# A change to a kernel

A Trainium2 kernel in Tile for eight cores. Each change is traced through the code before it is run; then its result is given, and at the end why.

## The inputs

From the reference program:

~~~python
kernel_name = 'mk_xattn_ffn_d1_seqx_r4_3d2392'
~~~

The reference program's inputs, by name, type and shape, before any split over the cores:

~~~text
x: bfloat16 [32, 128, 1024]
ctx_4096: bfloat16 [32, 128, 1024]
L0_xattn_Wq: bfloat16 [512, 128]
L0_xattn_Wkv: bfloat16 [1024, 128]
L0_xattn_Wout: bfloat16 [128, 512]
L0_xattn_b_out: bfloat16 [128]
L0_xattn_g: bfloat16 [1, 128, 1]
L0_ffn_A: bfloat16 [64, 16, 1024]
L0_ffn_B: bfloat16 [64, 1024, 16]
L0_ffn_Wr: bfloat16 [64, 1024]
~~~

## The kernel

This version passes the check below. Lines that stand in the diff are not repeated here, as marked.

~~~python
import ml_dtypes
import numpy as np
from concourse import mybir
from concourse.libnrt import PhysicalAddress, get_dma_mask_from_physical, logical_to_physical_core_id
BF = mybir.dt.bfloat16
F32 = mybir.dt.float32
ALU = mybir.AluOpType
# ... lines 8 to 14 stand in the diff
def input_shard_spec():
    core = ("core_a", "core_b", "hbm")
    return {"x": (core, None, None), "ctx_4096": (core, None, None)}
def const_table():
    p = np.arange(128)
    ident = np.eye(128)
    mean = np.full((128, 128), 1.0 / 128)
    eb = np.zeros((128, 4, 32))
    e2 = np.zeros((128, 4, 128))
    for i in range(4):
        for m in range(32):
            eb[:, i, m] = (m % 8) == 2 * i + p // 64
# ... lines 27 to 36 stand in the diff
    def __init__(self, eng, dur, fn, deps, prio):
        self.eng, self.dur, self.fn, self.deps, self.prio = eng, dur, fn, [d for d in deps if d is not None], prio
        self.alloc, self.free = [], []
        self.start = self.end = None
class Slot:
    def __init__(self, tag):
        self.tag, self.users, self.index = tag, [], None
class Plan:
    LAT = 0.12
    SLACK = 0.2
    def __init__(self):
        self.ops, self.bufs, self.base = [], {}, 0.0
    def op(self, eng, dur, fn, deps=(), new=(), use=(), ready=0.0, prio=None):
        o = Op(eng, dur, fn, deps, prio)
        o.ready = ready
        o.batch = self.base
        o.alloc = list(new)
        for s in list(new) + list(use):
            s.users.append(o)
        self.ops.append(o)
        return o
    def schedule(self):
        rank, tail = {}, {}
        for o in self.ops:
            rank[o] = max([o.ready] + [rank[d] + d.dur + self.LAT for d in o.deps])
        for o in reversed(self.ops):
            tail[o] = o.dur + self.LAT + max(tail.get(o, 0.0), 0.0)
            for d in o.deps:
                tail[d] = max(tail.get(d, 0.0), tail[o])
        for n, o in enumerate(self.ops):
            if o.prio is None:
                o.prio = o.batch + (rank[o] if MODE else -tail[o])
        busy = {}
        free = {t: [(0.0, i) for i in range(n)] for t, n in self.bufs.items()}
        left = {id(s): len(s.users) for o in self.ops for s in o.alloc}
        owner = {o: [] for o in self.ops}
        for o in self.ops:
            for s in o.alloc:
                for u in s.users:
                    owner[u].append(s)
        wait, order = list(self.ops), []
        while wait:
            found = []
            for o in wait:
                if any(d.end is None for d in o.deps) or any(s.index is None and s not in o.alloc for s in owner[o]):
                    continue
                t = max([o.ready, busy.get(o.eng, 0.0)] + [d.end + (self.LAT if d.eng is not o.eng else 0.0) for d in o.deps])
                need = {}
                for s in o.alloc:
                    need[s.tag] = need.get(s.tag, 0) + 1
                ok = True
                for tag, n in need.items():
                    if len(free[tag]) < n:
                        ok = False
                        break
                    t = max(t, sorted(free[tag])[n - 1][0])
                if not ok:
                    continue
                found.append((t, o))
            assert found, "no operation can run"
            first = min(t for t, _ in found)
            t, o = min(((t, o) for t, o in found if t <= first + self.SLACK), key=lambda f: (f[1].prio, f[0]))
            o.start, o.end = t, t + o.dur
            busy[o.eng] = o.end
            for s in o.alloc:
                free[s.tag].sort()
                s.index = free[s.tag].pop(0)[1]
            for s in owner[o]:
                left[id(s)] -= 1
                if left[id(s)] == 0:
                    free[s.tag].append((max(u.end for u in s.users) + self.LAT, s.index))
            wait.remove(o)
            order.append(o)
        return order
class Kernel:
    def __init__(self, tc, ins, outs, wp, pp):
        self.tc, self.nc, self.ins, self.out = tc, tc.nc, ins, outs[0]
        self.wp, self.pp = wp, pp
        self.plan = Plan()
        self.buf = {}
    def pool(self, tag, n, shape, dtype):
        self.plan.bufs[tag] = n
        self.buf[tag] = [self.wp.tile(shape, dtype, name=f"{tag}{i}") for i in range(n)]
    def bank(self, tag, n, cols):
        self.plan.bufs[tag] = n
        self.buf[tag] = [self.pp.tile([128, cols], F32, name=f"{tag}{i}") for i in range(n)]
    def at(self, slot):
        return self.buf[slot.tag][slot.index]
    def bf(self, slot):
        t = self.at(slot)
        return t[:].bitcast(BF)
    def load(self):
# ... lines 129 to 140 stand in the diff
        x, c = ins["x"], ins["ctx_4096"]
# ... lines 142 to 209 stand in the diff
        for t in self.buf["cT"]:
            self.nc.gpsimd.memset(t[:, :, 128:129], 1.0)
        self.bank("mm", 3, 1024)
        self.bank("sm", 2, 512)
# ... lines 214 to 225 stand in the diff
            for i in range(4):
                nc.tensor.matmul(at(q)[:, i * n:(i + 1) * n], self.wkT[:, i * 128:(i + 1) * 128], self.csub[:].rearrange("p b n -> p (b n)"), start=True, stop=True)
        def red():
            nc.vector.tensor_reduce(out=self.rm[:], in_=at(q)[:].rearrange("p (m n) -> p m n", n=NSUB), axis=AX.X, op=ALU.max)
# ... lines 230 to 262 stand in the diff
                    nc.tensor.matmul(
                        at(m)[:, 512 * e + 128 * i:512 * e + 128 * i + 128], self.wv_n[64 * e:64 * e + 64, i, :], self.woT[64 * e:64 * e + 64, i, :], start=True, stop=True
                    )
        def ev():
            nc.scalar.activation(self.u[:].rearrange("p i e o -> p e i o"), at(m)[:].rearrange("p (e i o) -> p e i o", e=2, i=4), ACT.Copy, scale=0.125)
        def bias():
# ... lines 269 to 317 stand in the diff
        def stats(j):
            nc.vector.bn_stats(out=at(st)[:, 6 * j:6 * j + 6], in_=src()[:, 512 * j:512 * j + 512])
            if j:
                nc.vector.bn_aggr(out=at(mv)[:, 0:2], in_=at(st)[:].rearrange("p (j s) -> p j s", j=2))
        def rstd():
            rs = at(mv)[:, 2:3]
            nc.scalar.activation(rs, at(mv)[:, 1:2], ACT.Ln, bias=self.eps[:])
            nc.scalar.activation(rs, rs, ACT.Exp, scale=-0.5)
        a = P.op(DVE, 0.6, lambda: stats(0), deps, new=[st], use=use, ready=ready)
        b = P.op(DVE, 0.68, lambda: stats(1), [a], new=[mv], use=[st] + use)
        c = P.op(AE, 0.33, rstd, [b], use=[mv])
        return P.op(
            DVE, 0.46,
            lambda: nc.vector.tensor_scalar(out=dst()[:], in0=src()[:], scalar1=at(mv)[:, 0:1], scalar2=at(mv)[:, 2:3], op0=ALU.subtract, op1=ALU.mult),
            [c], use=[mv] + use, new=[dst.slot],
        )
    def ref(self, slot):
        f = lambda: self.at(slot)
        f.slot = slot
        return f
# ... lines 338 to 349 stand in the diff
            def mm():
                for e in range(2):
                    t = 2 * j + e
# ... lines 353 to 359 stand in the diff
        ns = []
        def ppiece(h):
            m = Slot("sm")
            def mm(e):
                i = 2 * h + e
                for t in range(8):
                    nc.tensor.matmul(at(m)[:, 256 * e:256 * e + 129], at(kT)[:, t, i * 128:(i + 1) * 128], at(cT)[:, t, 0:129], start=(t == 0), stop=(t == 7))
            def nrm():
                pp = at(m)[:].rearrange("p (e o) -> p e o", e=2)
# ... lines 369 to 376 stand in the diff
        w = Slot("sm")
        def trp():
            for i in range(4):
                nc.tensor.transpose(bf(w)[:, i * 128:(i + 1) * 128], at(pn)[:, i, :], self.ident)
        o = P.op(PE, 0.25, trp, ns, new=[w, pT], use=[pn])
        self.pT = pT
        self.d_pT = P.op(DVE, 0.35, lambda: nc.vector.tensor_copy(at(pT)[:].rearrange("p h d -> p (h d)"), bf(w)[:, 0:512]), [o], use=[w, pT])
# ... lines 384 to 397 stand in the diff
        s = Slot("sm")
        def sums():
            for i in range(4):
                for g in range(4):
                    nc.tensor.matmul(
                        at(s)[32 * g:32 * g + 32, 0:256], self.eb[:, i, :], at(eq)[:, i, 256 * g:256 * g + 256], start=(i == 0), stop=(i == 3), tile_position=(0, 32 * g)
                    )
# ... lines 405 to 411 stand in the diff
            m = [Slot("mm"), Slot("mm")]
            def mm():
                for e in range(2):
                    for g in range(4):
                        nc.tensor.matmul(
                            at(m[g // 2])[:, 512 * (g % 2) + 256 * e:512 * (g % 2) + 256 * e + 256], self.e2[32 * g:32 * g + 8, 2 * h + e, :], at(rq)[32 * g:32 * g + 8, :],
                            start=True, stop=True, tile_position=(32 * g, 0),
                        )
            def mul(g):
                sl = (slice(None), slice(2 * h, 2 * h + 2), slice(512 * g, 512 * g + 512))
                nc.vector.tensor_tensor(
# ... lines 423 to 429 stand in the diff
            spread(h)
# ... lines 431 to 437 stand in the diff
                for e in range(2):
                    nc.tensor.matmul(at(w)[64 * e:64 * e + 64, i * 128:(i + 1) * 128], at(pT)[:, 2 * i + e, :], self.u[:, i, e, :], start=True, stop=True)
        a = P.op(PE, 0.47, tmm, [d_pT, self.d_u], new=[w, tT], use=[pT])
        t = P.op(AE, 0.48, lambda: nc.scalar.activation(at(tT)[:].rearrange("p i o -> p (i o)"), at(w)[:], ACT.Copy), [a], use=[w, tT])
        def omm():
# ... lines 443 to 460 stand in the diff
        xn, s, xT, c, m, gt, hg, s2, hT, m2 = (Slot(t) for t in ("xn", "sm", "xT", "sm", "mm", "gt", "hg", "sm", "hT", "mm"))
        d_xn = self.norm(self.ref(x2), self.ref(xn), [self.d_x2], [x2])
# ... lines 463 to 481 stand in the diff
            nc.vector.max(out=part(0, 8), in_=pc())
            nc.vector.tensor_scalar(out=part(16, 17), in0=part(0, 1), scalar1=-1.0, scalar2=None, op0=ALU.mult)
            nc.vector.match_replace(out=part(32, 96), in_to_replace=part(0, 8), in_values=pc(), imm_value=-1e30)
        def top2():
            nc.vector.max(out=part(8, 16), in_=part(32, 96))
            nc.vector.match_replace(out=part(96, 160), in_to_replace=part(8, 16), in_values=part(32, 96), imm_value=-1e30)
        def gates():
            nc.vector.scalar_tensor_tensor(out=part(224, 288), in0=part(96, 160), scalar=-1e30, in1=part(160, 224), op0=ALU.is_equal, op1=ALU.mult, accum_out=part(17, 18))
            nc.vector.reciprocal(part(18, 19), part(17, 18))
            nc.vector.tensor_scalar(out=part(224, 288), in0=part(224, 288), scalar1=part(18, 19), scalar2=2.0, op0=ALU.mult, op1=ALU.mult)
        g1 = P.op(DVE, 0.45, top1, [o_c], use=[c, gt])
        ex = P.op(AE, 0.22, lambda: nc.scalar.activation(part(160, 224), pc(), ACT.Exp, bias=part(16, 17)), [g1], use=[c, gt])
        g2 = P.op(DVE, 0.35, top2, [g1], use=[gt])
        g3 = P.op(DVE, 0.5, gates, [g2, ex], use=[gt])
        def gate():
            nc.vector.tensor_tensor(
                out=at(hg)[:].rearrange("p (k r) -> p k r", r=16), in0=at(m)[:].rearrange("p (k r) -> p k r", r=16),
# ... lines 499 to 518 stand in the diff
            self.attn_k(b)
            self.attn_q(b)
            if b == 0:
                self.prep_u()
                self.prep_ffn()
            self.attn_o(b)
            self.ffn(b)
        order = P.schedule()
        return order
def kernel(tc, ins, outs):
    nc = tc.nc
    out = outs[0]
    with tc.sbuf_pool(name="wp", bufs=1) as wp, tc.psum_pool(name="pp", bufs=1) as pp:
        k = Kernel(tc, ins, outs, wp, pp)
        every = nc.dram_tensor("every", [NB, 7, 128, D], BF)
        k.load()
        k.tables()
        mine = k.x
        with tc.collective(replica_groups=[list(range(8))], shared_outs=[every[:]], sems=NB) as cc:
            with tc.manual_schedule(engines={PE, AE, DVE, POOL}):
                for o in k.trace():
                    o.fn()
            for arm in tc.SwitchCoreId([ET.Pool], n=128):
                r, me = arm.logical % 8, arm.pa.phys
                for b in range(NB):
                    if r == 0:
                        if b == 0:
                            cc.wait_entry_barrier(synchronizes=[every[:]])
                        n = sum(bin(get_dma_mask_from_physical(logical_to_physical_core_id(arm.logical + q), me)).count("1") for q in range(1, 8))
                        cc.wait_inc(cc.sems[b], n, acquire=[every[b]])
                        continue
                    t = PhysicalAddress.from_phys(logical_to_physical_core_id(arm.logical - r), node_id=arm.node_id_4)
                    cc.remote_dma(every[b, r - 1], mine[b][:], remote_sem=cc.sems[b], pid=t.pnc, routing_id=t.rid, dma_engine_mask=get_dma_mask_from_physical(me, t.phys))
            for arm in tc.SwitchCoreId([ET.SP], n=128):
                if arm.logical % 8 == 0:
                    for b in range(NB):
                        nc.sync.dma_start(out=out[b, :, :], in_=mine[b][:])
                        nc.sync.dma_start(out=out[NB + b::NB, :, :], in_=every[b])
~~~

## The check

Each version is built for the chip and then run in the instruction-level simulator with its race detector on. The run must end, and the outputs must be finite and agree with the reference within bounds. A version can fail by a data race, a semaphore race, a deadlock, NaN or inf, wrong values, a read of memory that it has not written, or a refusal by the build. The simulator fills memory that was never written with NaN and refuses most reads of bytes that still belong to an earlier tile. Tile gives a tile its slot at its first write; tiles of one tag take their slots in the order in which the code first writes them, while other ready work may be reordered; a deadlock over slots is found when the kernel is built. The race detector takes semaphore waits and drains, with what follows from them, as order. Queue order serves between TensorE's matmuls and transposes, except in the row-tile case below; on another engine it does not order a compute instruction's write after an earlier compute instruction's read, whatever the distance. It also counts as data races, when nothing orders them, two engines on one PSUM bank and 32-partition quadrant, reads included; two matmuls from different row tiles of one tiling mode into one bank and quadrant; and two Pool instructions in which different Q7 cores both read or both write the same 16 partitions, the cores being counted from each operand's start partition. A wait on an engine's compute instruction covers its earlier compute instructions. Most reads of SBUF or PSUM bytes last written under another tensor's name are refused, padding included.

## Change 1, to the kernel above

~~~diff
--- before.py
+++ after.py
@@ -8,7 +8,7 @@
 AX = mybir.AxisListType
 ACT = mybir.ActivationFunctionType
 ET = mybir.EngineType
-PE, AE, DVE, POOL = ET.PE, ET.Activation, ET.DVE, ET.Pool
+PE, AE, DVE, POOL, SP = ET.PE, ET.Activation, ET.DVE, ET.Pool, ET.SP
 NB = 4
 D = 1024
 NSUB = 32
@@ -27,10 +27,9 @@
         for r in range(128):
             if r % 32 < 8:
                 e2[r, i, :] = (r % 32) == 2 * i + p // 64
-    half = np.zeros((128, 128))
-    half[0, :] = -0.5
-    half[1, :] = 0.5
-    return np.concatenate([ident, mean, eb.reshape(128, 128), e2.reshape(128, 512), half], axis=1).astype(ml_dtypes.bfloat16)
+    row0 = np.zeros((128, 128))
+    row0[::32, :] = 1.0
+    return np.concatenate([ident, mean, eb.reshape(128, 128), e2.reshape(128, 512), row0], axis=1).astype(ml_dtypes.bfloat16)
 MODE = 0
 PERIOD = 12.0
 class Op:
@@ -129,12 +128,11 @@
         nc, wp, ins = self.nc, self.wp, self.ins
         table = nc.inline_tensor(const_table())
         cst = wp.tile([128, 1024], BF, name="cst")
-        self.cst = cst
         self.ident = cst[:, 0:128]
         self.mean = cst[:, 128:256]
         self.eb = cst[:, 256:384].rearrange("p (i m) -> p i m", i=4)
         self.e2 = cst[:, 384:896].rearrange("p (i m) -> p i m", i=4)
-        self.half = cst[:, 896:1024]
+        self.row0 = cst[:, 896:1024]
         self.eps = wp.tile([128, 1], F32, name="eps")
         nc.vector.memset(self.eps[:], 1e-5)
         nc.scalar.preload_act_table_set("natural_log_exp_and_others")
@@ -142,68 +140,70 @@
         self.x = [wp.tile([128, D], BF, name=f"x{b}") for b in range(NB)]
         self.c = [wp.tile([128, D], BF, name=f"c{b}") for b in range(NB)]
         wkv = ins["L0_xattn_Wkv"]
-        self.wk_n = wp.tile([128, 4, 128], BF, name="wk_n")
+        self.wkT = wp.tile([128, 512], BF, name="wkT")
+        self.wqT = wp.tile([128, 512], BF, name="wqT")
+        self.woT = wp.tile([128, 4, 128], BF, name="woT")
+        self.wrT = wp.tile([128, 8, 64], BF, name="wrT")
+        self.aT = wp.tile([128, 8, D], BF, name="aT")
+        self.bw = wp.tile([128, 64, 128], BF, name="bw")
         self.wv_n = wp.tile([128, 4, 128], BF, name="wv_n")
-        self.wq_n = wp.tile([128, 4, 128], BF, name="wq_n")
-        self.wo_n = wp.tile([128, 512], BF, name="wo_n")
-        self.wr_n = wp.tile([64, D], BF, name="wr_n")
         self.csub = wp.tile([128, NB, NSUB], BF, name="csub")
         self.bg = wp.tile([128, 2], BF, name="bg")
-        self.an = [wp.tile([128, D], BF, name=f"an{t}") for t in range(8)]
-        self.bn = [wp.tile([128, 8, 8, 16], BF, name=f"bn{t}") for t in range(8)]
-        a = ins["L0_ffn_A"][:, :, :].rearrange("(t k) r d -> t (k r) d", t=8)
+        self.bn = wp.tile([128, 64, 8, 16], BF, name="bn")
+        self.bl = wp.tile([128, 8, D], BF, name="bl")
+        self.cR = [wp.tile([128, 8, 128], BF, name=f"cR{b}") for b in range(NB)]
         bsrc = ins["L0_ffn_B"][:, :, :].rearrange("k (h l) r -> h k (l r)", l=8)
-        nc.sync.dma_start(out=self.wk_n[:], in_=wkv[0:512, :].rearrange("(i p) c -> p i c", p=128))
-        nc.scalar.dma_start(out=cst[:], in_=table[:])
-        nc.sync.dma_start(out=self.x[0][:], in_=x[0, :, :])
-        nc.scalar.dma_start(out=self.wq_n[:], in_=ins["L0_xattn_Wq"][:, :].rearrange("(i p) c -> p i c", p=128))
+        flip = nc.sync.dma_start_transpose
+        flip(out=self.wkT[:], in_=wkv[0:512, :])
+        nc.scalar.dma_start(out=self.x[0][:], in_=x[0, :, :])
         nc.sync.dma_start(out=self.csub[:], in_=c[:, :, 0:NSUB].rearrange("b p n -> p b n"))
-        nc.sync.dma_start(out=self.c[0][:], in_=c[0, :, :])
+        flip(out=self.wqT[:], in_=ins["L0_xattn_Wq"][:, :])
+        nc.scalar.dma_start(out=self.c[0][:], in_=c[0, :, :])
+        nc.sync.dma_start(out=cst[:], in_=table[:])
+        flip(out=self.cR[0][:], in_=c[0, :, :])
         nc.sync.dma_start(out=self.x[1][:], in_=x[1, :, :])
         nc.sync.dma_start(out=self.c[1][:], in_=c[1, :, :])
+        flip(out=self.woT[:], in_=ins["L0_xattn_Wout"][:, :])
         nc.sync.dma_start(out=self.wv_n[:], in_=wkv[512:1024, :].rearrange("(i p) c -> p i c", p=128))
-        nc.sync.dma_start(out=self.wo_n[:], in_=ins["L0_xattn_Wout"][:, :])
         nc.sync.dma_start(out=self.bg[:, 0:1], in_=ins["L0_xattn_b_out"][:].unsqueeze(1))
         nc.sync.dma_start(out=self.bg[:, 1:2], in_=ins["L0_xattn_g"][0, :, :])
-        nc.sync.dma_start(out=self.wr_n[:], in_=ins["L0_ffn_Wr"][:, :])
-        for t in range(4):
-            nc.sync.dma_start(out=self.an[t][:], in_=a[t])
-            nc.sync.dma_start(out=self.bn[t][:].rearrange("p k l r -> p k (l r)"), in_=bsrc[:, 8 * t:8 * t + 8, :])
+        bn = self.bn[:].rearrange("p k l r -> p k (l r)")
+        nc.sync.dma_start(out=bn[:, 0:32, :], in_=bsrc[:, 0:32, :])
+        flip(out=self.cR[1][:], in_=c[1, :, :])
+        flip(out=self.wrT[:], in_=ins["L0_ffn_Wr"][:, :])
+        nc.sync.dma_start(out=bn[:, 32:64, :], in_=bsrc[:, 32:64, :])
         nc.sync.dma_start(out=self.c[2][:], in_=c[2, :, :])
         nc.sync.dma_start(out=self.x[2][:], in_=x[2, :, :])
-        for t in range(4, 8):
-            nc.sync.dma_start(out=self.an[t][:], in_=a[t])
-            nc.sync.dma_start(out=self.bn[t][:].rearrange("p k l r -> p k (l r)"), in_=bsrc[:, 8 * t:8 * t + 8, :])
+        flip(out=self.cR[2][:], in_=c[2, :, :])
+        flip(out=self.aT[:], in_=ins["L0_ffn_A"][:, :, :].rearrange("k r d -> (k r) d"))
         nc.sync.dma_start(out=self.c[3][:], in_=c[3, :, :])
         nc.sync.dma_start(out=self.x[3][:], in_=x[3, :, :])
-        self.t_wk, self.t_cst, self.t_x0, self.t_wq, self.t_c0 = 3.0, 3.2, 4.0, 4.5, 5.6
-        self.t_in = [5.6, 7.2, 15.5, 22.0]
-        self.t_wo = 8.6
-        self.t_a = [10.0 + 1.5 * t + (1.5 if t >= 4 else 0.0) for t in range(8)]
+        flip(out=self.cR[3][:], in_=c[3, :, :])
+        self.t_wk, self.t_wq, self.t_x0, self.t_c0, self.t_cst = 3.0, 6.0, 3.0, 4.5, 6.5
+        self.t_x, self.t_c = [3.0, 9.0, 22.0, 33.0], [4.5, 9.7, 22.0, 33.0]
+        self.t_cR = [8.5, 18.0, 25.0, 36.0]
+        self.t_wo, self.t_b, self.t_a, self.t_wr = 11.0, [18.0, 24.0], 33.0, 20.0
     def tables(self):
         wp = self.wp
-        self.wkT = wp.tile([128, 512], BF, name="wkT")
-        self.wqT = wp.tile([128, 512], BF, name="wqT")
         self.nshift = wp.tile([128, 1], F32, name="nshift")
         self.u = wp.tile([128, 4, 2, 128], BF, name="u")
-        self.woT = wp.tile([128, 4, 128], BF, name="woT")
         self.wos = wp.tile([128, 4], F32, name="wos")
         self.bc = wp.tile([128, 1], F32, name="bc")
         self.g = wp.tile([128, 1], F32, name="g")
         self.gb = wp.tile([128, 1], F32, name="gb")
-        self.wrT = wp.tile([128, 8, 64], BF, name="wrT")
-        self.aT = wp.tile([128, 8, D], BF, name="aT")
-        self.bw = wp.tile([128, 8, D], BF, name="bw")
         self.rm = wp.tile([128, 16], F32, name="rm")
         self.mx = wp.tile([128, 2], BF, name="mx")
         self.mn = wp.tile([128, 1], F32, name="mn")
         self.m2 = wp.tile([2, 1], BF, name="m2")
+        self.half = wp.tile([2, 128], BF, name="half")
+        self.nc.vector.memset(self.half[:], 0.5)
+        self.nc.vector.memset(self.half[0:1, :], -0.5)
         for tag, n, shape, dt in (
             ("cT", 2, [128, 8, 132], BF), ("kT", 2, [128, 8, 512], BF), ("xl", 2, [128, D], BF), ("eq", 2, [128, 4, D], BF),
-            ("qn", 2, [128, 4, D], BF), ("sq", 1, [128, D], BF), ("y", 2, [128, D], BF), ("lv", 1, [128, D], F32), ("rs", 1, [128, D], BF),
+            ("qn", 2, [128, 4, D], BF), ("sq", 1, [128, D], BF), ("y", 2, [128, D], BF), ("lv", 1, [128, 256], F32), ("rs", 1, [128, 256], BF),
             ("z", 1, [128, D], BF), ("x2", 2, [128, D], BF), ("xn", 1, [128, D], BF), ("xT", 2, [128, 8, 128], BF), ("hg", 1, [128, D], BF),
             ("hT", 1, [128, 8, 128], BF), ("pn", 2, [128, 4, 128], BF), ("pT", 2, [128, 8, 64], BF), ("tT", 2, [128, 4, 128], BF),
-            ("ls", 1, [128, 256], F32), ("rq", 2, [128, 256], BF), ("bl", 2, [128, 8, 128], BF), ("st", 4, [128, 12], F32), ("mv", 4, [128, 4], F32),
+            ("ls", 1, [128, 256], F32), ("rq", 2, [128, 256], BF), ("st", 4, [128, 12], F32), ("mv", 4, [128, 4], F32),
             ("rk", 2, [128, 4], F32), ("gt", 2, [128, 304], F32),
         ):
             self.pool(tag, n, shape, dt)
@@ -214,12 +214,6 @@
     def prep_k(self):
         nc, P = self.nc, self.plan
         at, bf = self.at, self.bf
-        s = Slot("sm")
-        def tr():
-            for i in range(4):
-                nc.tensor.transpose(bf(s)[:, i * 128:(i + 1) * 128], self.wk_n[:, i, :], self.ident)
-        a = P.op(PE, 0.45, tr, new=[s], ready=self.t_cst)
-        self.d_wk = P.op(DVE, 0.35, lambda: nc.vector.tensor_copy(self.wkT[:], bf(s)[:, 0:512]), [a], use=[s])
         q = Slot("sm")
         n = NB * NSUB
         def mm():
@@ -230,33 +224,21 @@
             nc.vector.tensor_reduce(out=self.mx[:, 0:1], in_=self.rm[:], axis=AX.X, op=ALU.max)
             nc.vector.tensor_reduce(out=self.mn[:], in_=self.rm[:], axis=AX.X, op=ALU.min)
             nc.vector.tensor_scalar(out=self.mx[:, 1:2], in0=self.mn[:], scalar1=-1.0, scalar2=None, op0=ALU.mult)
-        b = P.op(PE, 0.45, mm, [self.d_wk], new=[q], ready=5.0)
+        b = P.op(PE, 0.45, mm, new=[q], ready=self.t_wk + 0.5)
         c = P.op(DVE, 0.85, red, [b], use=[q])
         t = Slot("sm")
-        d = P.op(PE, 0.1, lambda: nc.tensor.transpose(bf(t)[0:2, 0:128], self.mx[:], self.ident), [c], new=[t])
+        d = P.op(PE, 0.1, lambda: nc.tensor.transpose(bf(t)[0:2, 0:128], self.mx[:], self.ident), [c], new=[t], ready=self.t_cst)
         e = P.op(DVE, 0.15, lambda: nc.vector.tensor_reduce(out=self.m2[:], in_=bf(t)[0:2, 0:128], axis=AX.X, op=ALU.max), [d], use=[t])
         v = Slot("sm")
-        f = P.op(PE, 0.06, lambda: nc.tensor.matmul(at(v)[:, 0:1], self.half[0:2, :], self.m2[:], start=True, stop=True), [e], new=[v])
+        f = P.op(PE, 0.06, lambda: nc.tensor.matmul(at(v)[:, 0:1], self.half[:], self.m2[:], start=True, stop=True), [e], new=[v])
         self.d_sh = P.op(DVE, 0.1, lambda: nc.vector.tensor_copy(self.nshift[:], at(v)[:, 0:1]), [f], use=[v])
-    def prep_q(self):
-        nc, P, bf = self.nc, self.plan, self.bf
-        s = Slot("sm")
-        def tr():
-            for i in range(4):
-                nc.tensor.transpose(bf(s)[:, i * 128:(i + 1) * 128], self.wq_n[:, i, :], self.ident)
-        a = P.op(PE, 0.45, tr, new=[s], ready=self.t_wq)
-        self.d_wq = P.op(DVE, 0.35, lambda: nc.vector.tensor_copy(self.wqT[:], bf(s)[:, 0:512]), [a], use=[s])
     def prep_u(self):
-        nc, P, at, bf = self.nc, self.plan, self.at, self.bf
-        s, m, w = Slot("sm"), Slot("mm"), Slot("sm")
-        def tr():
-            for i in range(4):
-                nc.tensor.transpose(bf(s)[:, i * 128:(i + 1) * 128], self.wo_n[:, i * 128:(i + 1) * 128], self.ident)
+        nc, P, at = self.nc, self.plan, self.at
+        m, w = Slot("mm"), Slot("sm")
         def centre():
-            ps = bf(s)[:, 0:512].rearrange("p (i o) -> p i o", i=4)
-            nc.vector.tensor_reduce(out=self.wos[:], in_=ps, axis=AX.X, op=ALU.add)
+            nc.vector.tensor_reduce(out=self.wos[:], in_=self.woT[:], axis=AX.X, op=ALU.add)
             nc.vector.tensor_scalar(out=self.wos[:], in0=self.wos[:], scalar1=1.0 / 128, scalar2=None, op0=ALU.mult)
-            nc.vector.tensor_tensor(out=self.woT[:], in0=ps, in1=self.wos[:].unsqueeze(2).to_broadcast([128, 4, 128]), op=ALU.subtract)
+            nc.vector.tensor_tensor(out=self.woT[:], in0=self.woT[:], in1=self.wos[:].unsqueeze(2).to_broadcast([128, 4, 128]), op=ALU.subtract)
         def mm():
             for i in range(4):
                 for e in range(2):
@@ -269,49 +251,24 @@
             nc.vector.tensor_tensor(out=self.bc[:], in0=self.bg[:, 0:1], in1=at(w)[:, 0:1], op=ALU.subtract)
             nc.vector.tensor_copy(self.g[:], self.bg[:, 1:2])
             nc.vector.tensor_tensor(out=self.gb[:], in0=self.bc[:], in1=self.g[:], op=ALU.mult)
-        a = P.op(PE, 0.3, tr, new=[s], ready=self.t_wo)
-        b = P.op(DVE, 1.2, centre, [a], use=[s])
+        b = P.op(DVE, 1.2, centre, ready=self.t_wo)
         c = P.op(PE, 0.4, mm, [b], new=[m])
         self.d_u = P.op(AE, 0.95, ev, [c], use=[m])
         f = P.op(PE, 0.06, lambda: nc.tensor.matmul(at(w)[:, 0:1], self.mean, self.bg[:, 0:1], start=True, stop=True), new=[w], ready=self.t_wo + 0.5)
         self.d_b = P.op(DVE, 0.2, bias, [f], use=[w])
     def prep_ffn(self):
-        nc, P, bf = self.nc, self.plan, self.bf
-        s = Slot("sm")
-        def trr():
-            for d in range(8):
-                nc.tensor.transpose(bf(s)[:, d * 64:(d + 1) * 64], self.wr_n[:, d * 128:(d + 1) * 128], self.ident[0:64, 0:64])
-        a = P.op(PE, 0.4, trr, new=[s], ready=self.t_a[0] - 1.0)
-        self.d_wr = P.op(DVE, 0.35, lambda: nc.vector.tensor_copy(self.wrT[:], bf(s)[:, 0:512].rearrange("p (d k) -> p d k", d=8)), [a], use=[s])
-        self.d_a, self.d_bw = [], []
-        def one_a(h):
-            m = Slot("mm")
-            def tr(e):
-                t = 2 * h + e
-                for d in range(8):
-                    nc.tensor.transpose(bf(m)[:, 1024 * e + d * 128:1024 * e + (d + 1) * 128], self.an[t][:, d * 128:(d + 1) * 128], self.ident)
-            def ev(e):
-                t = 2 * h + e
-                nc.vector.tensor_copy(self.aT[:, :, t * 128:(t + 1) * 128], bf(m)[:, 1024 * e:1024 * e + 1024].rearrange("p (d k) -> p d k", d=8))
-            o0 = P.op(PE, 0.5, lambda: tr(0), new=[m], ready=self.t_a[2 * h])
-            o1 = P.op(PE, 0.5, lambda: tr(1), use=[m], deps=[o0], ready=self.t_a[2 * h + 1])
-            self.d_a.append(P.op(DVE, 0.6, lambda: ev(0), [o0], use=[m]))
-            self.d_a.append(P.op(DVE, 0.6, lambda: ev(1), [o1], use=[m]))
-        def one_b(t):
-            l, s = Slot("bl"), Slot("sm")
-            r = P.op(POOL, 0.98, lambda: nc.gpsimd.tensor_copy(at(l)[:].rearrange("p l (k r) -> p l k r", r=16), self.bn[t][:].rearrange("p k l r -> p l k r")), new=[l], ready=self.t_a[t] + 0.7)
-            def tr():
-                for i in range(8):
-                    nc.tensor.transpose(bf(s)[:, i * 128:(i + 1) * 128], at(l)[:, i, :], self.ident)
-            def ev():
-                nc.scalar.activation(self.bw[:, t, :].rearrange("p (h l) -> p h l", l=8), bf(s).rearrange("p (l h) -> p h l", l=8), ACT.Copy)
-            o = P.op(PE, 0.5, tr, [r], new=[s], use=[l])
-            self.d_bw.append(P.op(AE, 0.9, ev, [o], use=[s]))
-        at = self.at
-        for h in range(4):
-            one_a(h)
-            one_b(2 * h)
-            one_b(2 * h + 1)
+        nc, P = self.nc, self.plan
+        self.d_bw = []
+        def reorder(q):
+            k = slice(16 * q, 16 * q + 16)
+            nc.gpsimd.tensor_copy(self.bl[:, :, 256 * q:256 * q + 256].rearrange("p l (k r) -> p l k r", r=16), self.bn[:, k, :, :].rearrange("p k l r -> p l k r"))
+        def flip(h):
+            nc.sync.dma_start_transpose(out=self.bw[:, 32 * h:32 * h + 32, :], in_=self.bl[:, 4 * h:4 * h + 4, :].rearrange("p l k -> p (l k)"))
+        for q in range(4):
+            last = P.op(POOL, 1.95, lambda q=q: reorder(q), ready=self.t_b[q // 2])
+        for h in range(2):
+            last = P.op(SP, 5.5, lambda h=h: flip(h), [last])
+            self.d_bw.append(last)
     def norm(self, src, dst, deps, use, ready=0.0):
         nc, P, at = self.nc, self.plan, self.at
         st, mv = Slot("st"), Slot("mv")
@@ -338,12 +295,8 @@
     def attn_k(self, b):
         nc, P, at, bf = self.nc, self.plan, self.at, self.bf
         c = self.c[b]
-        s, cT, kT, pn, rk, pT = Slot("sm"), Slot("cT"), Slot("kT"), Slot("pn"), Slot("rk"), Slot("pT")
-        def tr():
-            for t in range(8):
-                nc.tensor.transpose(bf(s)[:, t * 128:(t + 1) * 128], c[:, t * 128:(t + 1) * 128], self.ident)
-        a = P.op(PE, 0.47, tr, new=[s, cT], ready=self.t_in[b])
-        ct = P.op(DVE, 0.6, lambda: nc.vector.tensor_copy(at(cT)[:, :, 0:128], bf(s).rearrange("p (t n) -> p t n", t=8)), [a], use=[s, cT])
+        cT, kT, pn, rk, pT = Slot("cT"), Slot("kT"), Slot("pn"), Slot("rk"), Slot("pT")
+        ct = P.op(POOL, 0.98, lambda: nc.gpsimd.tensor_copy(at(cT)[:, :, 0:128], self.cR[b][:]), new=[cT], ready=self.t_cR[b])
         ks = []
         def kpiece(j):
             m = Slot("mm")
@@ -353,7 +306,7 @@
                     nc.tensor.matmul(at(m)[:, 512 * e:512 * e + 512], c[:, t * 128:(t + 1) * 128], self.wkT[:], start=True, stop=True)
             def ex():
                 nc.scalar.activation(at(kT)[:, 2 * j:2 * j + 2, :], at(m)[:].rearrange("p (e n) -> p e n", e=2), ACT.Exp, bias=self.nshift[:])
-            o = P.op(PE, 0.44, mm, [self.d_wk], new=[m] if j else [m, kT], ready=self.t_in[b])
+            o = P.op(PE, 0.53, mm, new=[m] if j else [m, kT], ready=self.t_c[b])
             ks.append(P.op(AE, 1.0, ex, [o, self.d_sh], use=[m, kT]))
         for j in range(4):
             kpiece(j)
@@ -369,8 +322,8 @@
                 r = at(rk)[:, 2 * h:2 * h + 2]
                 nc.vector.reciprocal(r, pp[:, :, 128:129].rearrange("p e o -> p (e o)"))
                 nc.vector.tensor_tensor(out=at(pn)[:, 2 * h:2 * h + 2, :], in0=pp[:, :, 0:128], in1=r.unsqueeze(2).to_broadcast([128, 2, 128]), op=ALU.mult)
-            o0 = P.op(PE, 0.47, lambda: mm(0), ks + [ct], new=[m] if h else [m, pn, rk], use=[kT, cT])
-            o1 = P.op(PE, 0.47, lambda: mm(1), [o0], use=[m, kT, cT])
+            o0 = P.op(PE, 0.54, lambda: mm(0), ks + [ct], new=[m] if h else [m, pn, rk], use=[kT, cT])
+            o1 = P.op(PE, 0.54, lambda: mm(1), [o0], use=[m, kT, cT])
             ns.append(P.op(DVE, 0.5, nrm, [o1], use=[m, pn, rk]))
         for h in range(2):
             ppiece(h)
@@ -384,14 +337,14 @@
     def attn_q(self, b):
         nc, P, at, bf = self.nc, self.plan, self.at, self.bf
         xl, eq, ls, rq, qn = Slot("xl"), Slot("eq"), Slot("ls"), Slot("rq"), Slot("qn")
-        d_xl = self.norm(lambda: self.x[b], self.ref(xl), [], [], ready=self.t_x0 if b == 0 else self.t_in[b])
+        d_xl = self.norm(lambda: self.x[b], self.ref(xl), [], [], ready=self.t_x[b])
         qs = []
         def qpiece(i):
             m = Slot("mm")
             def mm():
                 for e in range(2):
                     nc.tensor.matmul(at(m)[:, 512 * e:512 * e + 512], self.wqT[:, i * 128:(i + 1) * 128], at(xl)[:, 512 * e:512 * e + 512], start=True, stop=True)
-            o = P.op(PE, 0.44, mm, [self.d_wq, d_xl], new=[m] if i else [m, eq], use=[xl])
+            o = P.op(PE, 0.53, mm, [d_xl], new=[m] if i else [m, eq], use=[xl], ready=self.t_wq)
             qs.append(P.op(AE, 0.9, lambda: nc.scalar.activation(at(eq)[:, i, :], at(m)[:], ACT.Exp), [o], use=[m, eq]))
         for i in range(4):
             qpiece(i)
@@ -405,7 +358,7 @@
         def recip():
             nc.scalar.activation(at(ls)[:], at(s)[:, 0:256], ACT.Ln)
             nc.scalar.activation(at(rq)[:], at(ls)[:], ACT.Exp, scale=-1.0)
-        o = P.op(PE, 0.5, sums, qs, new=[s, ls, rq], use=[eq])
+        o = P.op(PE, 0.55, sums, qs, new=[s, ls, rq], use=[eq])
         r = P.op(AE, 0.6, recip, [o], use=[s, ls, rq])
         self.qn, self.d_qn = qn, []
         def spread(h):
@@ -423,7 +376,7 @@
                     out=at(qn)[sl].rearrange("p e (g n) -> p g e n", g=2), in0=at(eq)[sl].rearrange("p e (g n) -> p g e n", g=2),
                     in1=at(m[g])[:].rearrange("p (g e n) -> p g e n", g=2, e=2), op=ALU.mult,
                 )
-            o = P.op(PE, 0.24, mm, [r], new=m if h else m + [qn], use=[rq])
+            o = P.op(PE, 0.27, mm, [r], new=m if h else m + [qn], use=[rq])
             for g in range(2):
                 self.d_qn.append(P.op(DVE, 1.14, lambda g=g: mul(g), [o], use=[m[g], eq, qn]))
         for h in range(2):
@@ -431,7 +384,7 @@
     def attn_o(self, b):
         nc, P, at = self.nc, self.plan, self.at
         pT, qn, d_pT, d_qn = self.pT, self.qn, self.d_pT, self.d_qn
-        w, tT, m, v = Slot("sm"), Slot("tT"), Slot("mm"), Slot("mm")
+        w, tT, m, v, vs = Slot("sm"), Slot("tT"), Slot("mm"), Slot("sm"), [Slot("mm"), Slot("mm")]
         sq, y, lv, rs, z, x2 = (Slot(t) for t in ("sq", "y", "lv", "rs", "z", "x2"))
         def tmm():
             for i in range(4):
@@ -443,18 +396,32 @@
             for i in range(4):
                 for e in range(2):
                     nc.tensor.matmul(at(m)[:, 512 * e:512 * e + 512], at(tT)[:, i, :], at(qn)[:, i, 512 * e:512 * e + 512], start=(i == 0), stop=(i == 3))
-        o = P.op(PE, 1.75, omm, [t] + d_qn, new=[m, sq, y], use=[tT, qn])
+        o = P.op(PE, 2.12, omm, [t] + d_qn, new=[m, sq, y], use=[tT, qn])
         s = P.op(AE, 1.0, lambda: nc.scalar.activation(at(sq)[:], at(m)[:], ACT.Square, bias=self.bc[:]), [o, self.d_b], use=[m, sq])
         yy = P.op(AE, 1.1, lambda: nc.scalar.activation(at(y)[:], at(m)[:], ACT.Identity, bias=self.gb[:], scale=self.g[:]), [o, self.d_b], use=[m, y])
         def vmm():
-            for e in range(2):
-                nc.tensor.matmul(at(v)[:, 512 * e:512 * e + 512], self.mean, at(sq)[:, 512 * e:512 * e + 512], start=True, stop=True)
-        vm = P.op(PE, 0.44, vmm, [s], new=[v, lv, rs], use=[sq])
-        l = P.op(AE, 1.0, lambda: nc.scalar.activation(at(lv)[:], at(v)[:], ACT.Ln, bias=self.eps[:]), [vm], use=[v, lv])
-        r = P.op(AE, 0.95, lambda: nc.scalar.activation(at(rs)[:], at(lv)[:], ACT.Exp, scale=-0.5), [l], use=[lv, rs])
-        zz = P.op(DVE, 0.6, lambda: nc.vector.tensor_tensor(out=at(z)[:], in0=at(y)[:], in1=at(rs)[:], op=ALU.mult), [r, yy], use=[y, rs], new=[z])
+            for g in range(4):
+                nc.tensor.matmul(at(v)[32 * g:32 * g + 32, 0:256], self.mean[:, 0:32], at(sq)[:, 256 * g:256 * g + 256], start=True, stop=True, tile_position=(0, 32 * g))
+        def rstd():
+            nc.scalar.activation(at(lv)[:], at(v)[:, 0:256], ACT.Ln, bias=self.eps[:])
+            nc.scalar.activation(at(rs)[:], at(lv)[:], ACT.Exp, scale=-0.5)
+        def spread():
+            for g in range(4):
+                nc.tensor.matmul(
+                    at(vs[g // 2])[:, 512 * (g % 2):512 * (g % 2) + 256], self.row0[32 * g:32 * g + 8, :], at(rs)[32 * g:32 * g + 8, :], start=True, stop=True, tile_position=(32 * g, 0)
+                )
+        def mul(g):
+            sl = slice(512 * g, 512 * g + 512)
+            nc.vector.tensor_tensor(
+                out=at(z)[:, sl].rearrange("p (g n) -> p g n", g=2), in0=at(y)[:, sl].rearrange("p (g n) -> p g n", g=2),
+                in1=at(vs[g])[:].rearrange("p (g n) -> p g n", g=2)[:, :, 0:256], op=ALU.mult,
+            )
+        vm = P.op(PE, 0.15, vmm, [s], new=[v, lv, rs], use=[sq])
+        r = P.op(AE, 0.6, rstd, [vm], use=[v, lv, rs])
+        sp = P.op(PE, 0.15, spread, [r], new=vs + [z], use=[rs])
+        zz = [P.op(DVE, 0.6, lambda g=g: mul(g), [sp, yy], use=[y, vs[g], z]) for g in range(2)]
         self.x2 = x2
-        self.d_x2 = P.op(DVE, 0.6, lambda: nc.vector.tensor_tensor(out=at(x2)[:], in0=at(z)[:], in1=self.x[b][:], op=ALU.add), [zz], use=[z], new=[x2])
+        self.d_x2 = P.op(DVE, 0.6, lambda: nc.vector.tensor_tensor(out=at(x2)[:], in0=at(z)[:], in1=self.x[b][:], op=ALU.add), zz, use=[z], new=[x2])
     def ffn(self, b):
         nc, P, at, bf = self.nc, self.plan, self.at, self.bf
         x2, res = self.x2, self.x[b]
@@ -463,19 +430,19 @@
         def tr(src, dst):
             for t in range(8):
                 nc.tensor.transpose(bf(dst)[:, t * 128:(t + 1) * 128], at(src)[:, t * 128:(t + 1) * 128], self.ident)
-        a = P.op(PE, 0.47, lambda: tr(xn, s), [d_xn], new=[s, xT], use=[xn])
+        a = P.op(PE, 0.54, lambda: tr(xn, s), [d_xn], new=[s, xT], use=[xn])
         e = P.op(AE, 0.9, lambda: nc.scalar.activation(at(xT)[:].rearrange("p t n -> p (t n)"), bf(s), ACT.Copy), [a], use=[s, xT])
         def scores():
             for d in range(8):
                 nc.tensor.matmul(at(c)[:, 0:64], at(xT)[:, d, :], self.wrT[:, d, :], start=(d == 0), stop=(d == 7))
-        o_c = P.op(PE, 0.3, scores, [e, self.d_wr], new=[c, gt], use=[xT])
+        o_c = P.op(PE, 0.3, scores, [e], new=[c, gt], use=[xT])
         def mmh(q):
             for d in range(2 * q, 2 * q + 2):
                 for e in range(2):
                     nc.tensor.matmul(at(m)[:, 512 * e:512 * e + 512], at(xT)[:, d, :], self.aT[:, d, 512 * e:512 * e + 512], start=(d == 0), stop=(d == 7))
         prev = None
         for q in range(4):
-            prev = P.op(PE, 0.88, lambda q=q: mmh(q), [e, prev] + (self.d_a if q == 0 else []), new=[] if q else [m, hg], use=[xT] + ([m] if q else []))
+            prev = P.op(PE, 1.06, lambda q=q: mmh(q), [e, prev], ready=self.t_a, new=[] if q else [m, hg], use=[xT] + ([m] if q else []))
         pc = lambda: at(c)[:, 0:64]
         part = lambda lo, hi: at(gt)[:, lo:hi]
         def top1():
@@ -499,20 +466,22 @@
                 in1=part(224, 288).unsqueeze(2).to_broadcast([128, 64, 16]), op=ALU.mult,
             )
         h = P.op(DVE, 1.14, gate, [prev, g3], use=[m, gt, hg])
-        a = P.op(PE, 0.47, lambda: tr(hg, s2), [h], new=[s2, hT], use=[hg])
+        a = P.op(PE, 0.54, lambda: tr(hg, s2), [h], new=[s2, hT], use=[hg])
         e = P.op(AE, 0.9, lambda: nc.scalar.activation(at(hT)[:].rearrange("p t n -> p (t n)"), bf(s2), ACT.Copy), [a], use=[s2, hT])
+        bw = self.bw[:].rearrange("p (l t) h -> p l t h", t=8)
         def mmo(q):
             for t in range(2 * q, 2 * q + 2):
                 for e in range(2):
-                    nc.tensor.matmul(at(m2)[:, 512 * e:512 * e + 512], at(hT)[:, t, :], self.bw[:, t, 512 * e:512 * e + 512], start=(t == 0), stop=(t == 7))
+                    nc.tensor.matmul(at(m2)[:, 512 * e:512 * e + 512], at(hT)[:, t, :], bw[:, 4 * e:4 * e + 4, t, :], start=(t == 0), stop=(t == 7))
         prev = None
         for q in range(4):
-            prev = P.op(PE, 0.88, lambda q=q: mmo(q), [e, prev] + (self.d_bw if q == 0 else []), new=[] if q else [m2], use=[hT] + ([m2] if q else []))
-        P.op(DVE, 1.14, lambda: nc.vector.tensor_tensor(out=res[:], in0=at(m2)[:], in1=at(x2)[:], op=ALU.add), [prev], use=[m2, x2])
+            prev = P.op(PE, 1.06, lambda q=q: mmo(q), [e, prev] + (self.d_bw if q == 0 else []), new=[] if q else [m2], use=[hT] + ([m2] if q else []))
+        P.op(DVE, 1.14, lambda: nc.vector.tensor_tensor(
+                out=res[:].rearrange("p (h l) -> p h l", l=8), in0=at(m2)[:].rearrange("p (l h) -> p h l", l=8), in1=at(x2)[:].rearrange("p (h l) -> p h l", l=8), op=ALU.add
+            ), [prev], use=[m2, x2])
     def trace(self):
         P = self.plan
         self.prep_k()
-        self.prep_q()
         x2 = None
         for b in range(NB):
             P.base = PERIOD * b
~~~

### Trace

1. The hunks in order.
- Constants: `SP` gets a name, and table columns 896:1024 become `row0`, with ones on rows 0, 32, 64 and 96.
- `load`: `wkT`, `wqT`, `woT`, `wrT`, `aT` and `cR[b]` are filled by `dma_start_transpose` on SP. `bn` is one tile and `bl` is a plain tile.
- `tables`: `half` is a [2,128] tile with two memsets; `lv` and `rs` shrink to 256 columns; `bw` moves to `load` as [128,64,128].
- `prep_k`, `prep_u`, `prep_ffn`: PE transposes go. Pool reorders `bn` into `bl`, and two SP transposes fill `bw`.
- `attn_k`: Pool copies `cR` into `cT`.
- `attn_q`: readiness times and durations, and the dependency on `d_wq` goes.
- `attn_o`: the variance moves to an `sm` bank with column tiles, then is spread into two `mm` slots.
- `ffn`: the moving operand and the final add follow the new `bw` layout.

2. Space. The fixed tiles come to about 97600 B per partition, the `tables` tiles about 2600 B, and the pools about 92600 B (`kT`, `eq` and `qn` are 16384 each). The total is near 193000 B, or 188 KiB, under the roughly 208 KiB usable. PSUM stays at 3×2 + 2 = 8 banks.

3. Layout of the transposed loads. Formerly `wk_n[p,i,c]` was `wkv[128i+p,c]`, and its transpose put it at `wkT[c,128i+p]`. A transpose of `wkv[0:512,:]` ([512,128]) into [128,512] gives the same; `wqT` is alike. `cR[b]` has out [128,8,128] from [128,1024]: taking the blocked meaning, element [p,t,n] is `c[n,128t+p]`, which the old eight transposes gave. `woT` has 4 blocks, `wrT` 8 blocks of 64 rows, and `aT` 8 blocks of 1024 rows, each matching its old readers. All dtypes are 2-byte, row counts 64, 128, 512 and 1024 are multiples of 16, and destinations are SBUF. The blocked 3-D form of the call is not printed, so its acceptance rests on the builder.

4. Can two transposing streams be in flight at once? The Trainium skill's DMA page says two streams of transposes silently corrupt each other. Every transpose here, the late `nc.sync.dma_start_transpose(out=self.bw...` included, is issued from SP. The scalar queue carries only plain copies, so there is a single stream.

5. Transposes beside remote traffic. The sends are `cc.remote_dma(every[b, r - 1], mine[b][:]...)`. All go toward the core with r == 0 and land in DRAM, so data writes alone form no cycle of cores. Tile serializes transposes against remote sends. Could that serialization lock? The `bw` flips wait only on Pool reorders and input loads, and the sends stand later in the code, so no flip waits on a send. How the entry barrier signals is not printed; this stays a residual risk.

6. `bw` by hand. `bn[h,k,l,r]` holds B[k, 8h+l, r]. `reorder(0)` writes `bl[:, :, 0:256]` from k 0..15; `reorder(2)` writes columns 512:768 from k 32..47; `reorder(3)` writes 768:1024 from k 48..63. Both operands are four-dimensional, partition included. `flip(0)` reads l 0..3, all 1024 columns, as [128,4096]; block i = 8l+t puts `bw[p,8l+t,h] = bl[h,l,128t+p]`. `flip(1)` fills blocks 32..63. The plan gives the first flip only `[last]`, but Pool runs the four in order, and Tile tracks the reads of `bl` itself. SP is absent from `engines={PE, AE, DVE, POOL}`, which leaves SP's order to the scheduler; its semaphores are still Tile's.

7. Consumer of `bw`. `bw[:, 4 * e:4 * e + 4, t, :]` is [128,4,128], 512 columns, into one bank of `m2`. Column 128l+h then holds output 8h+l. The final add reads `"p (l h) -> p h l"` from PSUM and `"p (h l) -> p h l"` for `x2` and `res`, which matches. It has one PSUM input.

8. `half`. All of [2,128] is set to 0.5, then row 0 to -0.5; both memsets run on DVE in code order, with Tile tracking the overlap. `m2` holds max and -min, so the product is -(max+min)/2, as before. K is 2 on both operands, starting at partition 0.

9. `vmm`. For g = 0, 1, 3: lhsT `self.mean[:, 0:32]`, rhs `sq[:, 256g:256g+256]`, out partitions 32g..32g+31, columns 0:256, tile (0,32g). This is four column tiles in distinct quadrants of one bank. The Trainium skill's PSUM page allows different column tiles in one bank. All 128 partitions of 0:256 are written, so `rstd` reads no stale bytes.

10. `spread` in `attn_o`. Row tiles (32g,0): g=0 goes to `vs[0]` bank 0, g=1 to `vs[0]` bank 1, g=2 and 3 to the two banks of `vs[1]`. Do two row tiles share a bank? No: `512 * (g % 2)` with `g // 2` gives four banks. Reuse of a bank by another row tile lies behind the DVE or ACT read that released the slot. `row0[32g:32g+8]` has one row of ones and seven zero rows, so each output row equals `rs[32g]`, and `rs` is written on all partitions.

11. `mul(g)`: y columns 512g + 256g' + n meet `vs[g]` section g', columns 0:256, which is group 2g+g'. The unwritten 256:512 of each bank is excluded by `[:, :, 0:256]`. While DVE reads `vs[0]`, PE may still write `vs[1]`, which is other banks.

12. Can the planner stall on `mm`? `sp` needs two slots together. Holders: `qpiece`, `attn_q`'s spread, `prep_u`'s `m` and the FFN's `m2` release with no further allocation; `kpiece` waits for `d_sh`, which needs `sm` slots; `omm`'s m goes after `s` and `yy`, which need only `d_b`; the FFN's `m` needs an `sm` for `c`, and every `sm` holder releases without asking for `mm`. `z` frees after `d_x2`, which needs one of two `x2`, freed by the FFN. No cycle appears, and the emitted order is topological.

13. `cT`. Pool writes columns 0:128 and earlier memset column 128; both operands start at partition 0, so cores match. Neither touches PSUM. The `woT` centring writes in place over identical addresses, ordered after its DMA.

14. Removed dependencies `d_wk`, `d_wq`, `d_wr` and `d_a` served the plan; the real RAW waits on DMA-filled tiles come from Tile. No printed line still reads `t_in`, `wk_n`, `an` or `cst` by attribute.

15. Weighing: nothing traced fails. The riskiest new access is the set of SP transposes, above all SBUF to SBUF into `bw`; the index identity of steps 6 and 7 closes its values and the single SP stream closes corruption. What remains is builder acceptance of those transposes and their meeting with the collective. The forecast is a pass.

Verdict before the run: it passes the check (chance of passing: 71 in 100).

### Result

The version read memory that it had not written, or went out of bounds.

~~~text
concourse.bass_interp.WorkerFailure: Worker process crashed during simulation: 1 (exit code 1), 2 (exit code 1), 3 (exit code 1), 4 (exit code 1), 5 (exit code 1), 6 (exit code 1), 7 (exit code 1), 8 (exit code 1)
Worker 1 raised RuntimeError: Attempt to read data for sbuf tensor bl_123 (id: 26) accessed memory that's partially uninitialized
(The other workers' errors are in this exception's `raised`, and on stderr.)
~~~

## Trying a fix

A read of `bl` met bytes not yet written; its only readers are the flips. The loop over `reorder(q)` overwrites `last`, so `flip(0)` depends on q=3 alone. `schedule` does not keep creation order, which only breaks ties: with MODE 0 the priority is `-tail`, and q=3, which feeds the flips, has the longest tail. At 24.0 it beats q=2 and ends at 25.95. Then q=2 can start at 25.95 and `flip(0)` at 26.07, within SLACK 0.2, and the longer tail wins again. The flip is emitted before `reorder(2)`, with columns 512:768 unwritten. Tile takes dependencies from emission order, so it cannot restore that write. The repair must give the first flip all four reorders; chaining them would add constraints that nothing needs. The second flip inherits them. No other printed loop drops a needed producer.

~~~diff
--- before.py
+++ after.py
@@ -265,9 +265,8 @@
         def flip(h):
             nc.sync.dma_start_transpose(out=self.bw[:, 32 * h:32 * h + 32, :], in_=self.bl[:, 4 * h:4 * h + 4, :].rearrange("p l k -> p (l k)"))
-        for q in range(4):
-            last = P.op(POOL, 1.95, lambda q=q: reorder(q), ready=self.t_b[q // 2])
+        deps = [P.op(POOL, 1.95, lambda q=q: reorder(q), ready=self.t_b[q // 2]) for q in range(4)]
         for h in range(2):
-            last = P.op(SP, 5.5, lambda h=h: flip(h), [last])
-            self.d_bw.append(last)
+            deps = [P.op(SP, 5.5, lambda h=h: flip(h), deps)]
+            self.d_bw += deps
     def norm(self, src, dst, deps, use, ready=0.0):
         nc, P, at = self.nc, self.plan, self.at
~~~

Both flips are now emitted after all four reorders, whose column ranges cover 0:1024 for every l, so Tile sees complete writes before each read. No slot, tile or byte is added, and neither the reorders nor the flips hold slots, so no slot cycle arises. The planned order moves a little. The first fault may have hidden wrong values from the SBUF transposes into `bw`, or a conflict with the collective; index arithmetic supports the former, so a pass is likely. Chance of passing: 84 in 100.

The patched version failed with a data race.

~~~text
   bass_rust.RaceCondition: Serialization hazard on a cycle of cores: each core sends the next a remote DMA, all can be in flight at once, and on each core one crossbar transpose can be in flight together with the DMA that arrives and the one it sends.
   core 0 > core 1: I-217 (complete once core 1's semaphore $255 >= 14); core 1's transpose I-449 (complete once core 1's semaphore $107 >= 64)
   core 1 > core 0: I-217 (complete once core 0's semaphore $255 >= 12); core 0's transpose I-449 (complete once core 0's semaphore $107 >= 64)
~~~

### A second try, on top of the first

The first fault is gone: the read of `bl` passed, and a hazard that the crash hid now shows. The message has cores 0 and 1 each sending the other I-217, while transpose I-449 can be in flight on both. The printed `cc.remote_dma` only goes toward r == 0, so I-217 is likely the ready signal sent on entering `tc.collective`. The flips into `bw`, added by the change, are traced after that entry. Nothing makes them wait for the arriving signal ($255 at 14 or 12) or for the outgoing one to land. Transposes in `load` precede the entry, and none is named. The repair must bring the flips before the entry too, so that signals follow every transpose. Tracing the plan before the collective does so, since it uses no part of `cc`; a barrier wait on every core would hold work instead.

~~~diff
--- before.py
+++ after.py
@@ -503,8 +503,8 @@
         k.tables()
         mine = k.x
+        with tc.manual_schedule(engines={PE, AE, DVE, POOL}):
+            for o in k.trace():
+                o.fn()
         with tc.collective(replica_groups=[list(range(8))], shared_outs=[every[:]], sems=NB) as cc:
-            with tc.manual_schedule(engines={PE, AE, DVE, POOL}):
-                for o in k.trace():
-                    o.fn()
             for arm in tc.SwitchCoreId([ET.Pool], n=128):
                 r, me = arm.logical % 8, arm.pa.phys
~~~

With every transpose traced before the collective, Tile's serialization should hold each core's outgoing signal until its flips are complete. A peer's signal may still arrive during a flip, but the core sends nothing then, so the cycle cannot close. Data sends still follow their producers, and space is unchanged. The risk is that ready signals are not serialized behind earlier transposes as assumed, or that values from the untested flips are wrong. A pass is more likely than not. Chance of passing: 75 in 100.

The patched version passed the check.

The run confirms that both faults are gone; the patched version was not run on a chip. It cures them. All planned work now stands before the collective in the code, although only the flips and the reorders that feed them need to; the run does not show whether any overlap is lost by it. The first try's "index arithmetic supports the former" reads the wrong way round: the arithmetic spoke for correct values in `bw`, not for wrong ones. That I-217 is a ready signal and I-449 a flip into `bw` stays inferred. The run tests both patches together and does not prove how Tile orders signals behind transposes.

## Why change 1 failed

`schedule()` keeps only `deps`, slots and start times; among the operations within `SLACK` of the earliest it picks by priority. Before the change, each `bl` buffer was a Slot with one writer, and its reader named that writer. A chip would be harmed: the late write to `bl` holds nothing back from the transpose, so `bw` receives whatever bytes stood there for k 32 to 47.

The second fault has its own rule. The Trainium skill's page on debugging hangs gives it: if remote writes, semaphore-only ones included, close a cycle of cores while each core has a transpose in flight with the write that arrives and the one it sends, every DMA ring can time out. Before the change the kernel had no crossbar transposes.

The trace in hindsight. Step 6 went wrong: "The plan gives the first flip only `[last]`, but Pool runs the four in order, and Tile tracks the reads of `bl` itself." It saw the missing edges, then closed them with two unchecked claims. Creation order is not emission order, and a write traced after a read cannot supply it. The tails, 2.07 for each of the first three reorders against 19.29 for `reorder(3)`, would have shown the reversal.

Step 5 asked the right question of the remote traffic, but its safety argument covers data writes alone. Its "Tile serializes transposes against remote sends" did not keep I-217 and I-449 apart in the first patched version. It left the signals of the entry as "a residual risk", and the second fault fits that gap: a send may still be landing, or a peer's signal arriving, when a later transpose starts. That "no flip waits on a send" was taken as comfort against a lock, while it speaks of the data sends that stand later in the code and leaves out the signals of the entry.

Step 12's "the emitted order is topological" is true only of the listed `deps`. Step 14's claim on DMA-filled tiles holds, because `load()` issues those DMAs before the planned operations; it does not extend to `bl`. Step 15's "the single SP stream closes corruption" concerns two transposing streams, not transposes beside remote writes. Step 9 lists g = 0, 1, 3 where `range(4)` also has g = 2; its count of four column tiles is right.

To carry over. When a planner reorders operations before they are traced, give each reader of a plain tile an edge, direct or through other operations, from every planned writer whose bytes it reads, and compute the priorities instead of assuming that one engine's operations keep their creation order. When a change brings in crossbar transposes, look at every remote write that can be in flight with them, the collective's own signals included, and order enough of them that no cycle can close; keeping all remote writes that touch a core apart from its transposes is the simple way.
